# A change to a kernel

A Trainium2 kernel in raw Bass. Each change is traced through the code before it is run; then its result is given, and at the end why.

## The inputs

From the reference program:

~~~python
kernel_name = 'mk_decoder_preln_d1_seqx_r8_9c7a1d'
~~~

The reference program's inputs, by name, type and shape:

~~~text
x: float32 [4, 512, 128]
ctx_768: float32 [4, 32, 96]
L0_attn_W_q: float32 [128, 128]
L0_attn_W_dkv: float32 [128, 32]
L0_attn_W_uk: float32 [32, 128]
L0_attn_W_uv: float32 [32, 128]
L0_attn_W_o: float32 [128, 128]
L0_attn_ln_gamma: float32 [32]
L0_attn_ln_beta: float32 [32]
L0_xattn_Wq: float32 [128, 512]
L0_xattn_Wk: float32 [96, 512]
L0_xattn_Wv: float32 [96, 512]
L0_xattn_Wo: float32 [512, 128]
L0_xattn_bo: float32 [128]
L0_ffn_w_gate: float32 [352, 128]
L0_ffn_w_up: float32 [352, 128]
L0_ffn_w_down: float32 [128, 352]
~~~

## The kernel

This version passes the check below. Parts that the changes do not touch are left out, as marked.

~~~python
import concourse.bass as bass
from concourse import mybir
from contextlib import ExitStack
B, S, DM = 4, 512, 128
P = 128
NT = S // P
H, HD = 16, 8
LAT = 32
NG, GH = 4, 4
XH, XD, XK, CW = 8, 64, 32, 96
XI = XH * XD
FF = 352
BLK = 16
FFB = FF // BLK
WALL = 3 * P + 3 * P + FF
R = 2
EPS = 1e-5
SCALE = float(HD) ** -0.5
XSCALE = float(XD) ** -0.5
ROUND = 1.5 * 2.0 ** 22
BIT_DOWN = 1.0 - 2.0 ** -24
NEG = -1.0e30
SPLIT = 6 * HD
Q_PARTS = [(0, 3), (0, 2), (0, 1)]
K_PARTS = [(0, 0, 0), (1, 1), (2,)]
OFF = [0, 512, 1024, 896]
def decoder_layer(nc, x, ctx_768, L0_attn_W_q, L0_attn_W_dkv, L0_attn_W_uk, L0_attn_W_uv, L0_attn_W_o,
# ... lines 28 to 30 left out
    ALU, ACT, AX = mybir.AluOpType, mybir.ActivationFunctionType, mybir.AxisListType
    parts_dram = nc.dram_tensor("parts_dram", (2, 6, H * HD, S), bf16).ap()
    ctx = ExitStack()
    with ctx:
        def sb(name, shape, dt=f32):
            return ctx.enter_context(nc.sbuf_tensor(name, shape, dt))
        def pb(name, cols=512, dt=f32):
            return ctx.enter_context(nc.psum_tensor(name, [P, cols], dt))
        def sem(name):
            return ctx.enter_context(nc.semaphore(name))
        wq_in = sb("wq_in", [P, DM])
        wuk_in = sb("wuk_in", [P, DM])
# ... lines 43 to 51 left out
        bo = sb("bo", [P, DM])
        cos = sb("cos", [P, S])
        sin = sb("sin", [P, S])
        context = sb("context", [B * XK, CW])
        contextT = sb("contextT", [CW, B * XK])
        kx = sb("kx", [P, 2, XI // P, B * XK])
        vx = sb("vx", [P, 2, XI // P, B * XK])
        xwqT = sb("xwqT", [P, XI // P, DM])
        xwq = sb("xwq", [P, XI])
        xwk = sb("xwk", [CW, XI])
        xwv = sb("xwv", [CW, XI])
        wraw = sb("wraw", [P, WALL])
        wnorm = sb("wnorm", [P, WALL])
        wexp = sb("wexp", [P, WALL])
        xwo = sb("xwo", [P, XI // P, DM])
        wqk = sb("wqk", [P, B, XH, XK])
        vwo = sb("vwo", [P, 2, B, DM])
        wscale = sb("wscale", [P, WALL // BLK])
# ... lines 70 to 72 left out
        ident = sb("ident", [P, P])
# ... lines 74 to 76 left out
        xin = sb("xin", [P, B, NT, DM])
# ... lines 78 to 97 left out
        nparts = sb("nparts", [P, NT, 2, GH], bf16)
        nrows = sb("nrows", [2 * GH, S], bf16)
        probs = [sb(f"probs{i}", [P, GH, 1280]) for i in range(2)]
        oT = sb("oT", [P, R, S])
        rsum = sb("rsum", [P, R, NT * GH])
        att = sb("att", [P, R, NT, H, HD])
        attT = sb("attT", [P, R, P])
        x1 = sb("x1", [P, R, DM])
        x1b = sb("x1b", [P, R, DM])
        stats2 = sb("stats2", [P, R, 6])
        mv2 = sb("mv2", [P, R, 2])
        var2 = sb("var2", [P, R])
        rstd2 = sb("rstd2", [P, R])
        xn2 = sb("xn2", [P, R, DM])
        xn2T = sb("xn2T", [P, R, P])
        xmax = sb("xmax", [P, R, XH])
        xsh = sb("xsh", [P, R, XH, XK])
        xexp = sb("xexp", [P, R, XH, XK])
        xden = sb("xden", [P, R, XH])
        xrden = sb("xrden", [P, R, XH])
        xprob = sb("xprob", [P, R, XH * XK])
        xprobT = sb("xprobT", [P, R, 2 * P])
        x2 = sb("x2", [P, R, DM])
        stats3 = sb("stats3", [P, R, 6])
        mv3 = sb("mv3", [P, R, 2])
        var3 = sb("var3", [P, R])
        rstd3 = sb("rstd3", [P, R])
        xn3 = sb("xn3", [P, R, DM])
        scalex = sb("scalex", [P, R, DM // BLK])
        recipx = sb("recipx", [P, R, DM // BLK])
        normx = sb("normx", [P, R, DM])
        expx = sb("expx", [P, R, DM])
        dqx = sb("dqx", [P, R, DM])
        dqxT = sb("dqxT", [P, R, P])
        tanh = sb("tanh", [P, R, FF])
        gated = sb("gated", [P, R, FF])
        hid = sb("hid", [P, R, FF])
        scaleh = sb("scaleh", [P, R, FFB])
        reciph = sb("reciph", [P, R, FFB])
        dqhT = sb("dqhT", [P, R, 3 * P])
        outr = sb("outr", [P, NT, DM])
        stp = [pb(f"stp{i}") for i in range(3)]
        mxp = [pb(f"mxp{i}") for i in range(2)]
        pvp = pb("pvp")
        misc = [pb(f"misc{i}") for i in range(2)]
        names = """consts_ready zeros_ready attn_w_loaded ffn_w_loaded xattn_w_loaded
            w_turned w_max w_scale w_recip w_norm w_clamp w_exp w_sum w_round w_dq w_tr w_evac
            set_mm set_evac stats1_d mv1_d var1_d rstd1_d xn_d xnT_mm xnT_d lat_mm lat_d statsl_d mvl_d varl_d
            rstdl_d latn_d latT_mm latT_d rope_mm turned_d roped_d high_d rest_d mid_d low_d v_mm va_d
# ... lines 147 to 156 left out
        def wait(eng, name, value):
            if not isinstance(value, int):
                eng.wait_ge(s[name], value)
                eng.nop(nofuse=True)
            elif value > 0:
                eng.wait_ge(s[name], value)
        def blocks(ap):
            return ap.rearrange("p (a c) -> p a c", c=BLK)
        def spread(ap, n):
            return ap.unsqueeze(2).to_broadcast([P, ap.shape[1], n])
        block = ctx.enter_context(nc.Block())
        def in_range(k):
            return 0 <= k < NSLOT
        @block.sync
        def _(sp):
            def load_x(b):
                sp.dma_start(xin[:, b, :, :], x[b].rearrange("(t p) n -> p t n", p=P)).then_inc(x_loaded[b], 16)
# ... lines 174 to 201 left out
            def store(k):
                wait(sp, "outr_d", k + 1)
                b, t = k // NT, k % NT
                sp.dma_start(out0[b, t * P:(t + 1) * P, :], outr[:, t, :]).then_inc(stored[t], 16)
# ... lines 206 to 219 left out
            sp.dma_start(wraw[:, 6 * P:WALL], L0_ffn_w_down).then_inc(s["ffn_w_loaded"], 16)
            for b in range(1, B):
                load_x(b)
            for n in range(-1, NSLOT + 8):
                b, g = n // NG, n % NG
                if in_range(n - 8):
                    store(n - 8)
                if g == 0 and 0 < b < B:
                    load_stacks(b, 1)
                if g == 2 and 0 <= b < B - 1:
# ... lines 230 to 237 left out
        def _(pool):
# ... lines 239 to 257 left out
                g.tensor_tensor(rstd[:, sl], var[:, sl], halfneg[:, sl], ALU.pow).then_inc(s["rstd" + name], 1)
# ... lines 259 to 280 left out
            def stage_a(k, u):
                r = k % R
                if u == 5:
                    rstd_of(mv2, var2, rstd2, "2_d", slice(r, r + 1), k)
                    wait(pool, "x1_d", k + 1)
                    wait(pool, "x2_d", k - R + 1)
                    g.tensor_tensor(x1b[:, r, :], x1[:, r, :], bo[:, :], ALU.add).then_inc(s["x1b_d"], 1)
            def stage_b(k, u):
                r = k % R
                if u == 4:
                    wait(pool, "xrden_d", k + 1)
                    wait(pool, "xprobT_mm", k - R + 1)
                    g.tensor_tensor(xprob[:, r, :].rearrange("p (h k) -> p h k", k=XK), xexp[:, r, :, :],
                                    spread(xrden[:, r, :], XK), ALU.mult).then_inc(s["xprob_d"], 1)
                if u == 7:
                    rstd_of(mv3, var3, rstd3, "3_d", slice(r, r + 1), k)
                if u == 9:
                    wait(pool, "recipx_d", k + 1)
                    wait(pool, "dqx_d", k - R + 1)
                    g.tensor_tensor(blocks(normx[:, r, :]), blocks(xn3[:, r, :]), spread(recipx[:, r, :], BLK),
                                    ALU.mult).then_inc(s["normx_d"], 1)
# ... lines 302 to 306 left out
            def stage_c(k, u):
                r = k % R
                if u == 0:
                    wait(pool, "dqxT_mm", k - R + 1)
                    finish_fp4(normx[:, r, :], expx[:, r, :], scalex[:, r, :], dqx[:, r, :], "sumx_d", "roundx_d",
                               "dqx_d", k)
                if u == 5:
                    wait(pool, "reciph_d", k + 1)
                    g.tensor_tensor(blocks(tanh[:, r, :]), blocks(hid[:, r, :]), spread(reciph[:, r, :], BLK),
                                    ALU.mult).then_inc(s["normh_d"], 1)
                if u == 7:
                    finish_fp4(tanh[:, r, :], gated[:, r, :], scaleh[:, r, :], hid[:, r, :], "sumh_d", "roundh_d",
                               "dqh_d", k)
# ... lines 320 to 352 left out
                project(0, *k)
            g.memset(kx[:, :, :, :], 0.0)
            g.memset(vx[:, :, :, :], 0.0).then_inc(s["consts_ready"], 1)
            for n in range(NSLOT + 8):
                b, g_ = n // NG, n % NG
                for u in range(10):
                    if in_range(n - 7):
                        stage_c(n - 7, u)
                    if in_range(n - 5):
                        stage_a(n - 5, u)
                    if in_range(n - 6):
                        stage_b(n - 6, u)
                    if b < B - 1:
                        project(b + 1, g_, u)
                    if b == 0:
# ... lines 368 to 371 left out
        def _(act):
            def copy(dst, src, scale=1.0):
                return nc.scalar.activation(dst, src, ACT.Copy, scale=scale)
# ... lines 375 to 456 left out
            def max_rows(n):
                act.wait_ge(s["nrows_mm"], n + 1)
                wait(act, "nrows_placed", 16 * n)
                copy(nrows[:, :], misc[1][0:2 * GH, 0:S // 2].bitcast(bf16)).then_inc(s["nrows_d"], 1)
            def values_out(n):
                act.wait_ge(s["pv_mm"], n + 1)
                wait(act, "oTT_mm", n - 1)
                copy(oT[:, n % R, :], pvp[:, :]).then_inc(s["oT_d"], 1)
            def stage_a(k, u):
                r = k % R
                if u == 2:
                    act.wait_ge(s["attT_mm"], k + 1)
                    wait(act, "o_mm", k - R + 1)
                    copy(attT[:, r, :], misc[0][:, 0:P]).then_inc(s["attT_d"], 1)
                if u == 8:
                    act.wait_ge(s["xn2T_mm"], k + 1)
                    wait(act, "sim_mm", k - R + 1)
                    copy(xn2T[:, r, :], misc[0][:, 0:P]).then_inc(s["xn2T_d"], 1)
            def stage_b(k, u):
                r = k % R
                if u == 2:
                    act.wait_ge(s["xsh_d"], k + 1)
                    wait(act, "xprob_d", k - R + 1)
                    nc.scalar.activation(xexp[:, r, :, :], xsh[:, r, :, :], ACT.Exp).then_inc(s["xexp_d"], 1)
                if u == 5:
                    act.wait_ge(s["xprobT_mm"], k + 1)
                    wait(act, "xo_mm", k - R + 1)
                    copy(xprobT[:, r, :], misc[0][:, 0:2 * P]).then_inc(s["xprobT_d"], 1)
            def stage_c(k, u):
                r = k % R
                if u == 2:
                    act.wait_ge(s["dqxT_mm"], k + 1)
                    wait(act, "up_mm", k - R + 1)
                    copy(dqxT[:, r, :], misc[1][:, 0:P]).then_inc(s["dqxT_d"], 1)
                if u == 3:
                    act.wait_ge(s["gate_mm"], k + 1)
                    wait(act, "dqh_d", k - R + 1)
                    nc.scalar.activation(tanh[:, r, :], misc[1][:, 0:FF], ACT.Tanh, scale=0.5)\
                        .then_inc(s["tanh_d"], 1)
                if u == 9:
                    act.wait_ge(s["dqhT_mm"], k + 1)
                    wait(act, "down_mm", k - R + 1)
                    copy(dqhT[:, r, 0:2 * P], misc[1][:, 0:2 * P])
                    copy(dqhT[0:FF - 2 * P, r, 2 * P:3 * P], misc[1][0:FF - 2 * P, 2 * P:3 * P])\
                        .then_inc(s["dqhT_d"], 1)
            act.wait_ge(s["attn_w_loaded"], 16 * 9)
            act.wait_ge(s["consts_ready"], 2)
# ... lines 504 to 507 left out
            project(0, 1, 9)
            project(0, 2, 1)
            max_rows(0)
            for n in range(NSLOT + 8):
                b, g = n // NG, n % NG
                for u in range(10):
                    if in_range(n - 7):
                        stage_c(n - 7, u)
                    if in_range(n - 5):
                        stage_a(n - 5, u)
                    if in_range(n - 6):
                        stage_b(n - 6, u)
                    if b < B - 1:
                        project(b + 1, g, u)
                    if 0 < b < B and (g, u) == (0, 9):
# ... lines 523 to 533 left out
        @block.vector
        def _(dve):
            v = nc.vector
            def row_stats(src, stats, mv, name, tiles, n):
                for t in tiles:
                    last = v.bn_stats(stats[:, t, :], src[:, t, :])
                last.then_inc(s["stats" + name], 1)
                wait(dve, "stats" + name, n + 1)
                for t in tiles:
                    last = v.bn_aggr(mv[:, t, :], stats[:, t, :])
                last.then_inc(s["mv" + name], 1)
            def norm_rows(src, dst, mv, rstd, name, tiles, n, done):
                wait(dve, "rstd" + name, n + 1)
                for t in tiles:
                    last = v.tensor_scalar(dst[:, t, :], src[:, t, :], mv[:, t, 0:1], rstd[:, t:t + 1],
                                           ALU.subtract, ALU.mult)
                last.then_inc(s[done], 1)
            def block_scale(src, scale, recip, max_name, scale_name, recip_name, n):
# ... lines 552 to 601 left out
            def max_unit(n, m):
                dve.wait_ge(s["mx_mm"], 12 * n + m + 1)
                if m == 0:
                    wait(dve, "nlow_d", n)
                i, h, k = MAX_UNITS[m]
                w = P * (i + 1)
                v.tensor_reduce(nmax[:, i, h:h + k], mxp[m % 2][:, 0:k * w].rearrange("p (h w) -> p h w", h=k),
                                axis=AX.X, op=ALU.max, negate=True).then_inc(s["nmax_d"], 1)
# ... lines 610 to 616 left out
            def normalise(n):
                b, g = n // NG, n % NG
                dve.wait_ge(s["oTT_mm"], n + 1)
                o = misc[0][:, :].rearrange("p (t h c) -> p t h c", t=NT, c=32)
                v.reciprocal(rsum[:, n % R, :].rearrange("p (t h) -> p t h", t=NT), o[:, :, :, HD])\
                    .then_inc(s["rsum_d"], 1)
                dve.wait_ge(s["rsum_d"], n + 1)
                wait(dve, "attT_mm", NT * (b - 1))
                total = rsum[:, n % R, :].rearrange("p (t h) -> p t h", t=NT).unsqueeze(3)
                v.tensor_tensor(att[:, b % R, :, GH * g:GH * g + GH, :], o[:, :, :, 0:HD],
                                total.to_broadcast([P, NT, GH, HD]), ALU.mult).then_inc(s["att_d"], 1)
            def stage_a(k, u):
                r = k % R
                if u == 4:
                    dve.wait_ge(s["o_mm"], k + 1)
                    wait(dve, "x1b_d", k - R + 1)
                    v.tensor_tensor(x1[:, r, :], misc[0][:, 0:DM], xin[:, k // NT, k % NT, :], ALU.add)\
                        .then_inc(s["x1_d"], 1)
                    dve.wait_ge(s["x1_d"], k + 1)
                    row_stats(x1, stats2, mv2, "2_d", [r], k)
                if u == 6:
                    wait(dve, "xn2T_mm", k - R + 1)
                    norm_rows(x1, xn2, mv2, rstd2, "2_d", [r], k, "xn2_d")
            def stage_b(k, u):
                r = k % R
                if u == 1:
                    dve.wait_ge(s["sim_mm"], k + 1)
                    sim = misc[0][:, 0:XH * XK].rearrange("p (h k) -> p h k", k=XK)
                    v.tensor_reduce(xmax[:, r, :], sim, axis=AX.X, op=ALU.max).then_inc(s["xmax_d"], 1)
                    dve.wait_ge(s["xmax_d"], k + 1)
                    wait(dve, "xexp_d", k - R + 1)
# ... lines 648 to 655 left out
                if u == 7:
                    dve.wait_ge(s["xo_mm"], k + 1)
                    dve.wait_ge(s["x1b_d"], k + 1)
                    wait(dve, "outr_d", k - R + 1)
                    v.tensor_tensor(x2[:, r, :], misc[0][:, 0:DM], x1b[:, r, :], ALU.add).then_inc(s["x2_d"], 1)
                    dve.wait_ge(s["x2_d"], k + 1)
                    row_stats(x2, stats3, mv3, "3_d", [r], k)
                if u == 9:
                    wait(dve, "normx_d", k - R + 1)
                    norm_rows(x2, xn3, mv3, rstd3, "3_d", [r], k, "xn3_d")
                    wait(dve, "xn3_d", k + 1)
                    wait(dve, "dqx_d", k - R + 1)
                    block_scale(xn3[:, r, :], scalex[:, r, :], recipx[:, r, :], "maxx_d", "scalex_d", "recipx_d", k)
            def stage_c(k, u):
# ... lines 670 to 673 left out
                if u == 4:
                    dve.wait_ge(s["tanh_d"], k + 1)
                    wait(dve, "roundh_d", k - R + 1)
                    v.scalar_tensor_tensor(gated[:, r, :], tanh[:, r, :], 1.0, misc[1][:, 0:FF], ALU.add, ALU.mult)\
                        .then_inc(s["gated_d"], 1)
                if u == 5:
                    dve.wait_ge(s["up_mm"], k + 1)
                    wait(dve, "dqhT_mm", k - R + 1)
                    v.scalar_tensor_tensor(hid[:, r, :], gated[:, r, :], 0.5, misc[1][:, 0:FF], ALU.mult, ALU.mult)\
                        .then_inc(s["hid_d"], 1)
                    dve.wait_ge(s["hid_d"], k + 1)
                    wait(dve, "dqh_d", k - R + 1)
# ... lines 686 to 688 left out
            def stage_d(k, u):
                if u == 0:
                    dve.wait_ge(s["down_mm"], k + 1)
                    if k >= NT:
                        dve.wait_ge(stored[k % NT], 16 * (k // NT))
                    v.tensor_tensor(outr[:, k % NT, :], misc[1][:, 0:DM], x2[:, k % R, :], ALU.add)\
                        .then_inc(s["outr_d"], 1)
            project(0, 0, 0)
            project(0, 0, 2)
# ... lines 698 to 701 left out
            for m in range(12):
                max_unit(0, m)
            max_parts(0)
            for n in range(NSLOT + 8):
                b, g = n // NG, n % NG
                for u in range(10):
                    if in_range(n - 8):
                        stage_d(n - 8, u)
                    if in_range(n - 7):
                        stage_c(n - 7, u)
                    if in_range(n - 2) and u == 0:
                        normalise(n - 2)
                    if in_range(n - 5):
                        stage_a(n - 5, u)
                    if in_range(n - 6):
                        stage_b(n - 6, u)
                    if b < B - 1:
                        project(b + 1, g, u)
                    if b == 0:
# ... lines 721 to 726 left out
        @block.tensor
        def _(pe):
            mm, tr = nc.tensor.matmul, nc.tensor.transpose
            reader = [None, None]
            def claim(bank, name, count):
                if reader[bank]:
                    wait(pe, *reader[bank])
                reader[bank] = (name, count)
                return misc[bank]
            def project(b, g, u):
                if (g, u) == (0, 4):
                    pe.wait_ge(s["xn_d"], b + 1)
# ... lines 739 to 806 left out
            def max_unit(n, m):
                b, g = n // NG, n % NG
                if m == 0 and g in (0, 2):
                    pe.wait_ge(s["k_half" + str(g // 2)], 16 * (b + 1))
                    pe.wait_ge(s["q_half" + str(g // 2)], 16 * (b + 1))
                wait(pe, "nmax_d", 12 * n + m - 1)
                i, h0, k = MAX_UNITS[m]
                w = P * (i + 1)
                for h in range(h0, h0 + k):
                    bank = mxp[m % 2][:, (h - h0) * w:(h - h0 + 1) * w]
                    hh = GH * g + h
                    mm(bank, qs[0:SPLIT, hh, i * P:(i + 1) * P], ks[0:SPLIT, hh, 0:w], start=True, stop=False)
                    last = mm(bank[:, i * P:w], identb[:, :], causal[:, :], start=False, stop=True)
                last.then_inc(s["mx_mm"], 1)
            def max_rows(n):
                pe.wait_ge(s["nlow_d"], n + 1)
                m = claim(1, "nrows_d", n + 1)[0:2 * GH, 0:S // 2].bitcast(bf16)
                for t in range(NT):
                    last = tr(m[:, t * P:(t + 1) * P], nparts[:, t, :, :].rearrange("p a h -> p (a h)"),
                              identb[:, :])
                last.then_inc(s["nrows_mm"], 1)
# ... lines 828 to 853 left out
            def values_turned(n):
                pe.wait_ge(s["oT_d"], n + 1)
                m = claim(0, "att_d", n + 1)
                for t in range(NT):
                    last = tr(m[:, t * P:(t + 1) * P], oT[:, n % R, t * P:(t + 1) * P], ident[:, :])
                last.then_inc(s["oTT_mm"], 1)
            def stage_a(k, u):
                r, b, t = k % R, k // NT, k % NT
                if u == 2:
                    pe.wait_ge(s["att_d"], NG * (b + 1))
                    m = claim(0, "attT_d", k + 1)
                    tr(m[:, 0:P], att[:, b % R, t, :, :].rearrange("p h d -> p (h d)"), ident[:, :])\
                        .then_inc(s["attT_mm"], 1)
                if u == 4:
                    pe.wait_ge(s["attT_d"], k + 1)
                    m = claim(0, "x1_d", k + 1)
                    mm(m[:, 0:DM], attT[:, r, :], wo[:, :], start=True, stop=True).then_inc(s["o_mm"], 1)
                if u == 8:
                    pe.wait_ge(s["xn2_d"], k + 1)
                    m = claim(0, "xn2T_d", k + 1)
                    tr(m[:, 0:P], xn2[:, r, :], ident[:, :]).then_inc(s["xn2T_mm"], 1)
            def stage_b(k, u):
                r, b = k % R, k // NT
                if u == 1:
                    pe.wait_ge(s["xn2T_d"], k + 1)
                    m = claim(0, "xsh_d", k + 1)
                    mm(m[:, 0:XH * XK], xn2T[:, r, :], wqk[:, b, :, :].rearrange("p h k -> p (h k)"),
                       start=True, stop=True).then_inc(s["sim_mm"], 1)
                if u == 5:
                    pe.wait_ge(s["xprob_d"], k + 1)
                    m = claim(0, "xprobT_d", k + 1)
                    for c in range(2):
                        last = tr(m[:, c * P:(c + 1) * P], xprob[:, r, c * P:(c + 1) * P], ident[:, :])
                    last.then_inc(s["xprobT_mm"], 1)
                if u == 7:
                    pe.wait_ge(s["xprobT_d"], k + 1)
                    m = claim(0, "x2_d", k + 1)
                    for c in range(2):
                        last = mm(m[:, 0:DM], xprobT[:, r, c * P:(c + 1) * P], vwo[:, c, b, :],
                                  start=(c == 0), stop=(c == 1))
                    last.then_inc(s["xo_mm"], 1)
            def stage_c(k, u):
                r = k % R
                if u == 2:
                    pe.wait_ge(s["dqx_d"], k + 1)
                    m = claim(1, "dqxT_d", k + 1)
                    tr(m[:, 0:P], dqx[:, r, :], ident[:, :]).then_inc(s["dqxT_mm"], 1)
                if u == 3:
                    pe.wait_ge(s["dqxT_d"], k + 1)
                    m = claim(1, "gated_d", k + 1)
                    mm(m[:, 0:FF], dqxT[:, r, :], wguT[:, 0, :], start=True, stop=True).then_inc(s["gate_mm"], 1)
                if u == 5:
                    m = claim(1, "hid_d", k + 1)
                    mm(m[:, 0:FF], dqxT[:, r, :], wguT[:, 1, :], start=True, stop=True).then_inc(s["up_mm"], 1)
                if u == 9:
                    pe.wait_ge(s["dqh_d"], k + 1)
                    m = claim(1, "dqhT_d", k + 1)
                    for c in range(3):
                        w = min(P, FF - c * P)
                        last = tr(m[0:w, c * P:(c + 1) * P], hid[:, r, c * P:c * P + w], ident[:, :])
                    last.then_inc(s["dqhT_mm"], 1)
            def stage_d(k, u):
                if u == 0:
                    pe.wait_ge(s["dqhT_d"], k + 1)
                    m = claim(1, "outr_d", k + 1)
                    for c in range(3):
                        w = min(P, FF - c * P)
                        last = mm(m[:, 0:DM], dqhT[0:w, k % R, c * P:(c + 1) * P], wdT[0:w, c, :],
                                  start=(c == 0), stop=(c == 2))
                    last.then_inc(s["down_mm"], 1)
# ... lines 924 to 931 left out
            for m in range(12):
                max_unit(0, m)
            max_rows(0)
            for n in range(NSLOT + 8):
                b, g = n // NG, n % NG
                for u in range(10):
                    if in_range(n):
                        score_unit(n, u)
                    if in_range(n - 8):
                        stage_d(n - 8, u)
                    if in_range(n - 7):
                        stage_c(n - 7, u)
                    if in_range(n - 2) and u == 0:
                        values_turned(n - 2)
                    if in_range(n - 5):
                        stage_a(n - 5, u)
                    if in_range(n - 6):
                        stage_b(n - 6, u)
                    if b < B - 1:
                        project(b + 1, g, u)
                    if 0 < b < B and (g, u) == (0, 9):
# ... lines 953 to 960 left out
                    if in_range(n - 1) and u in (1, 3, 5, 7):
                        values(n - 1, u // 2)
NSLOT = B * NG
MAX_STEPS = [(0, 1), (2,), (3, 4), (5,), (6, 7), (8,), (9, 10), (11,), (), ()]
SET_UP = [(0, 0), (0, 1), (0, 2), (0, 5), (0, 7), (0, 8), (1, 0), (1, 1), (2, 0), (2, 2), (2, 5)]
MAX_UNITS = [(3, 0, 1), (3, 1, 1), (3, 2, 1), (3, 3, 1), (2, 0, 1), (2, 1, 1), (2, 2, 1), (2, 3, 1),
             (1, 0, 2), (1, 2, 2), (0, 0, 2), (0, 2, 2)]
_INS = ['x', 'ctx_768', 'L0_attn_W_q', 'L0_attn_W_dkv', 'L0_attn_W_uk', 'L0_attn_W_uv', 'L0_attn_W_o',
# ... lines 969 to 977 left out
def kernel(**inputs):
# ... lines 979 to 985 left out
    for name, a in [(n, inputs[n]) for n in _INS] + [("rope_cos", cos), ("rope_sin", sin)]:
        a = _np.ascontiguousarray(a)
        arrays[f"in_{name}"] = a
        args[name] = nc.dram_tensor(f"in_{name}", a.shape, _mybir.dt.from_np(a.dtype), kind="ExternalInput").ap()
    args["out0"] = nc.dram_tensor("out_0", (B, S, DM), _mybir.dt.float32, kind="ExternalOutput").ap()
# ... lines 991 to 994 left out
~~~

## The check

Each version is built for the chip and then run in the instruction-level simulator with its race detector on. The run must end, and the outputs must be finite and agree with the reference within bounds. A version can fail by a data race, a semaphore race, a deadlock, NaN or inf, wrong values, a read of memory that it has not written, or a refusal by the build. The simulator fills memory that was never written with NaN and refuses most reads of bytes that still belong to an earlier tile.

## Change 1, to the kernel above

~~~diff
--- before.py
+++ after.py
@@ -13,7 +13,9 @@
 BLK = 16
 FFB = FF // BLK
 WALL = 3 * P + 3 * P + FF
-R = 2
+R = 4
+RX = R + 1
+G2 = 2
 EPS = 1e-5
 SCALE = float(HD) ** -0.5
 XSCALE = float(XD) ** -0.5
@@ -36,6 +38,25 @@
             return ctx.enter_context(nc.sbuf_tensor(name, shape, dt))
         def pb(name, cols=512, dt=f32):
             return ctx.enter_context(nc.psum_tensor(name, [P, cols], dt))
+        space = sb("space", [P, SPACE])
+        used = {"early": 0, "late": 0}
+        def carve(user, shape):
+            size = 1
+            for d in shape[1:]:
+                size *= d
+            at = used[user]
+            used[user] += size
+            assert used[user] <= SPACE
+            ap = space[0:shape[0], at:at + size]
+            if len(shape) == 3:
+                return ap.rearrange("p (a b) -> p a b", a=shape[1])
+            if len(shape) == 4:
+                return ap.rearrange("p (a b c) -> p a b c", a=shape[1], b=shape[2])
+            return ap
+        def early(shape):
+            return carve("early", shape)
+        def late(shape):
+            return carve("late", shape)
         def sem(name):
             return ctx.enter_context(nc.semaphore(name))
         wq_in = sb("wq_in", [P, DM])
@@ -52,18 +73,18 @@
         bo = sb("bo", [P, DM])
         cos = sb("cos", [P, S])
         sin = sb("sin", [P, S])
-        context = sb("context", [B * XK, CW])
-        contextT = sb("contextT", [CW, B * XK])
-        kx = sb("kx", [P, 2, XI // P, B * XK])
-        vx = sb("vx", [P, 2, XI // P, B * XK])
-        xwqT = sb("xwqT", [P, XI // P, DM])
-        xwq = sb("xwq", [P, XI])
-        xwk = sb("xwk", [CW, XI])
-        xwv = sb("xwv", [CW, XI])
-        wraw = sb("wraw", [P, WALL])
-        wnorm = sb("wnorm", [P, WALL])
-        wexp = sb("wexp", [P, WALL])
-        xwo = sb("xwo", [P, XI // P, DM])
+        context = early([B * XK, CW])
+        contextT = early([CW, B * XK])
+        kx = early([P, 2, XI // P, B * XK])
+        vx = early([P, 2, XI // P, B * XK])
+        xwqT = early([P, XI // P, DM])
+        xwq = early([P, XI])
+        xwk = early([CW, XI])
+        xwv = early([CW, XI])
+        wraw = early([P, WALL])
+        wnorm = early([P, WALL])
+        wexp = early([P, WALL])
+        xwo = early([P, XI // P, DM])
         wqk = sb("wqk", [P, B, XH, XK])
         vwo = sb("vwo", [P, 2, B, DM])
         wscale = sb("wscale", [P, WALL // BLK])
@@ -98,48 +119,51 @@
         nparts = sb("nparts", [P, NT, 2, GH], bf16)
         nrows = sb("nrows", [2 * GH, S], bf16)
         probs = [sb(f"probs{i}", [P, GH, 1280]) for i in range(2)]
-        oT = sb("oT", [P, R, S])
-        rsum = sb("rsum", [P, R, NT * GH])
-        att = sb("att", [P, R, NT, H, HD])
-        attT = sb("attT", [P, R, P])
-        x1 = sb("x1", [P, R, DM])
-        x1b = sb("x1b", [P, R, DM])
+        oT = sb("oT", [P, G2, S])
+        rsum = sb("rsum", [P, G2, NT * GH])
+        att = sb("att", [P, G2, NT, H, HD])
+        attT = late([P, R, P])
+        x1 = late([P, R, DM])
+        x1b = late([P, RX, DM])
         stats2 = sb("stats2", [P, R, 6])
         mv2 = sb("mv2", [P, R, 2])
         var2 = sb("var2", [P, R])
         rstd2 = sb("rstd2", [P, R])
-        xn2 = sb("xn2", [P, R, DM])
-        xn2T = sb("xn2T", [P, R, P])
+        xn2 = late([P, R, DM])
+        xn2T = late([P, R, P])
         xmax = sb("xmax", [P, R, XH])
-        xsh = sb("xsh", [P, R, XH, XK])
-        xexp = sb("xexp", [P, R, XH, XK])
+        xsh = late([P, R, XH, XK])
+        xexp = late([P, R, XH, XK])
         xden = sb("xden", [P, R, XH])
         xrden = sb("xrden", [P, R, XH])
-        xprob = sb("xprob", [P, R, XH * XK])
-        xprobT = sb("xprobT", [P, R, 2 * P])
-        x2 = sb("x2", [P, R, DM])
+        xprob = late([P, R, XH * XK])
+        xprobT = late([P, R, 2 * P])
+        x2 = late([P, RX, DM])
         stats3 = sb("stats3", [P, R, 6])
         mv3 = sb("mv3", [P, R, 2])
         var3 = sb("var3", [P, R])
         rstd3 = sb("rstd3", [P, R])
-        xn3 = sb("xn3", [P, R, DM])
+        xn3 = late([P, R, DM])
         scalex = sb("scalex", [P, R, DM // BLK])
         recipx = sb("recipx", [P, R, DM // BLK])
-        normx = sb("normx", [P, R, DM])
-        expx = sb("expx", [P, R, DM])
-        dqx = sb("dqx", [P, R, DM])
-        dqxT = sb("dqxT", [P, R, P])
-        tanh = sb("tanh", [P, R, FF])
-        gated = sb("gated", [P, R, FF])
-        hid = sb("hid", [P, R, FF])
+        normx = late([P, R, DM])
+        expx = late([P, R, DM])
+        dqx = late([P, R, DM])
+        dqxT = late([P, R, P])
+        tanh = late([P, R, FF])
+        gated = late([P, R, FF])
+        hid = late([P, R, FF])
         scaleh = sb("scaleh", [P, R, FFB])
         reciph = sb("reciph", [P, R, FFB])
-        dqhT = sb("dqhT", [P, R, 3 * P])
+        dqhT = late([P, R, 3 * P])
         outr = sb("outr", [P, NT, DM])
         stp = [pb(f"stp{i}") for i in range(3)]
         mxp = [pb(f"mxp{i}") for i in range(2)]
         pvp = pb("pvp")
         misc = [pb(f"misc{i}") for i in range(2)]
+        banks = misc + stp + mxp
+        def bank_of(k, side):
+            return side if k < LAST else 2 + k % NT
         names = """consts_ready zeros_ready attn_w_loaded ffn_w_loaded xattn_w_loaded
             w_turned w_max w_scale w_recip w_norm w_clamp w_exp w_sum w_round w_dq w_tr w_evac
             set_mm set_evac stats1_d mv1_d var1_d rstd1_d xn_d xnT_mm xnT_d lat_mm lat_d statsl_d mvl_d varl_d
@@ -167,6 +191,10 @@
         block = ctx.enter_context(nc.Block())
         def in_range(k):
             return 0 <= k < NSLOT
+        def lot(k):
+            if k == LAST:
+                return range(k, k + NT)
+            return [k] if 0 <= k < LAST else []
         @block.sync
         def _(sp):
             def load_x(b):
@@ -220,10 +248,10 @@
             sp.dma_start(wraw[:, 6 * P:WALL], L0_ffn_w_down).then_inc(s["ffn_w_loaded"], 16)
             for b in range(1, B):
                 load_x(b)
-            for n in range(-1, NSLOT + 8):
+            for n in range(-1, NSLOT + 5):
                 b, g = n // NG, n % NG
-                if in_range(n - 8):
-                    store(n - 8)
+                for k in lot(n - 8):
+                    store(k)
                 if g == 0 and 0 < b < B:
                     load_stacks(b, 1)
                 if g == 2 and 0 <= b < B - 1:
@@ -283,8 +311,8 @@
                 if u == 5:
                     rstd_of(mv2, var2, rstd2, "2_d", slice(r, r + 1), k)
                     wait(pool, "x1_d", k + 1)
-                    wait(pool, "x2_d", k - R + 1)
-                    g.tensor_tensor(x1b[:, r, :], x1[:, r, :], bo[:, :], ALU.add).then_inc(s["x1b_d"], 1)
+                    wait(pool, "x2_d", k - RX + 1)
+                    g.tensor_tensor(x1b[:, k % RX, :], x1[:, r, :], bo[:, :], ALU.add).then_inc(s["x1b_d"], 1)
             def stage_b(k, u):
                 r = k % R
                 if u == 4:
@@ -353,15 +381,15 @@
                 project(0, *k)
             g.memset(kx[:, :, :, :], 0.0)
             g.memset(vx[:, :, :, :], 0.0).then_inc(s["consts_ready"], 1)
-            for n in range(NSLOT + 8):
+            for n in range(NSLOT + 5):
                 b, g_ = n // NG, n % NG
                 for u in range(10):
-                    if in_range(n - 7):
-                        stage_c(n - 7, u)
-                    if in_range(n - 5):
-                        stage_a(n - 5, u)
-                    if in_range(n - 6):
-                        stage_b(n - 6, u)
+                    for k in lot(n - 7):
+                        stage_c(k, u)
+                    for k in lot(n - 5):
+                        stage_a(k, u)
+                    for k in lot(n - 6):
+                        stage_b(k, u)
                     if b < B - 1:
                         project(b + 1, g_, u)
                     if b == 0:
@@ -461,17 +489,17 @@
             def values_out(n):
                 act.wait_ge(s["pv_mm"], n + 1)
                 wait(act, "oTT_mm", n - 1)
-                copy(oT[:, n % R, :], pvp[:, :]).then_inc(s["oT_d"], 1)
+                copy(oT[:, n % G2, :], pvp[:, :]).then_inc(s["oT_d"], 1)
             def stage_a(k, u):
                 r = k % R
                 if u == 2:
                     act.wait_ge(s["attT_mm"], k + 1)
                     wait(act, "o_mm", k - R + 1)
-                    copy(attT[:, r, :], misc[0][:, 0:P]).then_inc(s["attT_d"], 1)
+                    copy(attT[:, r, :], banks[bank_of(k, 0)][:, 0:P]).then_inc(s["attT_d"], 1)
                 if u == 8:
                     act.wait_ge(s["xn2T_mm"], k + 1)
                     wait(act, "sim_mm", k - R + 1)
-                    copy(xn2T[:, r, :], misc[0][:, 0:P]).then_inc(s["xn2T_d"], 1)
+                    copy(xn2T[:, r, :], banks[bank_of(k, 0)][:, 0:P]).then_inc(s["xn2T_d"], 1)
             def stage_b(k, u):
                 r = k % R
                 if u == 2:
@@ -481,23 +509,23 @@
                 if u == 5:
                     act.wait_ge(s["xprobT_mm"], k + 1)
                     wait(act, "xo_mm", k - R + 1)
-                    copy(xprobT[:, r, :], misc[0][:, 0:2 * P]).then_inc(s["xprobT_d"], 1)
+                    copy(xprobT[:, r, :], banks[bank_of(k, 0)][:, 0:2 * P]).then_inc(s["xprobT_d"], 1)
             def stage_c(k, u):
                 r = k % R
                 if u == 2:
                     act.wait_ge(s["dqxT_mm"], k + 1)
                     wait(act, "up_mm", k - R + 1)
-                    copy(dqxT[:, r, :], misc[1][:, 0:P]).then_inc(s["dqxT_d"], 1)
+                    copy(dqxT[:, r, :], banks[bank_of(k, 1)][:, 0:P]).then_inc(s["dqxT_d"], 1)
                 if u == 3:
                     act.wait_ge(s["gate_mm"], k + 1)
                     wait(act, "dqh_d", k - R + 1)
-                    nc.scalar.activation(tanh[:, r, :], misc[1][:, 0:FF], ACT.Tanh, scale=0.5)\
+                    nc.scalar.activation(tanh[:, r, :], banks[bank_of(k, 1)][:, 0:FF], ACT.Tanh, scale=0.5)\
                         .then_inc(s["tanh_d"], 1)
                 if u == 9:
                     act.wait_ge(s["dqhT_mm"], k + 1)
                     wait(act, "down_mm", k - R + 1)
-                    copy(dqhT[:, r, 0:2 * P], misc[1][:, 0:2 * P])
-                    copy(dqhT[0:FF - 2 * P, r, 2 * P:3 * P], misc[1][0:FF - 2 * P, 2 * P:3 * P])\
+                    copy(dqhT[:, r, 0:2 * P], banks[bank_of(k, 1)][:, 0:2 * P])
+                    copy(dqhT[0:FF - 2 * P, r, 2 * P:3 * P], banks[bank_of(k, 1)][0:FF - 2 * P, 2 * P:3 * P])\
                         .then_inc(s["dqhT_d"], 1)
             act.wait_ge(s["attn_w_loaded"], 16 * 9)
             act.wait_ge(s["consts_ready"], 2)
@@ -508,15 +536,15 @@
             project(0, 1, 9)
             project(0, 2, 1)
             max_rows(0)
-            for n in range(NSLOT + 8):
+            for n in range(NSLOT + 5):
                 b, g = n // NG, n % NG
                 for u in range(10):
-                    if in_range(n - 7):
-                        stage_c(n - 7, u)
-                    if in_range(n - 5):
-                        stage_a(n - 5, u)
-                    if in_range(n - 6):
-                        stage_b(n - 6, u)
+                    for k in lot(n - 7):
+                        stage_c(k, u)
+                    for k in lot(n - 5):
+                        stage_a(k, u)
+                    for k in lot(n - 6):
+                        stage_b(k, u)
                     if b < B - 1:
                         project(b + 1, g, u)
                     if 0 < b < B and (g, u) == (0, 9):
@@ -534,18 +562,18 @@
         @block.vector
         def _(dve):
             v = nc.vector
-            def row_stats(src, stats, mv, name, tiles, n):
-                for t in tiles:
-                    last = v.bn_stats(stats[:, t, :], src[:, t, :])
+            def row_stats(src, stats, mv, name, tiles, n, places=None):
+                for t, at in zip(tiles, places or tiles):
+                    last = v.bn_stats(stats[:, t, :], src[:, at, :])
                 last.then_inc(s["stats" + name], 1)
                 wait(dve, "stats" + name, n + 1)
                 for t in tiles:
                     last = v.bn_aggr(mv[:, t, :], stats[:, t, :])
                 last.then_inc(s["mv" + name], 1)
-            def norm_rows(src, dst, mv, rstd, name, tiles, n, done):
+            def norm_rows(src, dst, mv, rstd, name, tiles, n, done, places=None):
                 wait(dve, "rstd" + name, n + 1)
-                for t in tiles:
-                    last = v.tensor_scalar(dst[:, t, :], src[:, t, :], mv[:, t, 0:1], rstd[:, t:t + 1],
+                for t, at in zip(tiles, places or tiles):
+                    last = v.tensor_scalar(dst[:, t, :], src[:, at, :], mv[:, t, 0:1], rstd[:, t:t + 1],
                                            ALU.subtract, ALU.mult)
                 last.then_inc(s[done], 1)
             def block_scale(src, scale, recip, max_name, scale_name, recip_name, n):
@@ -618,19 +646,19 @@
                 b, g = n // NG, n % NG
                 dve.wait_ge(s["oTT_mm"], n + 1)
                 o = misc[0][:, :].rearrange("p (t h c) -> p t h c", t=NT, c=32)
-                v.reciprocal(rsum[:, n % R, :].rearrange("p (t h) -> p t h", t=NT), o[:, :, :, HD])\
+                v.reciprocal(rsum[:, n % G2, :].rearrange("p (t h) -> p t h", t=NT), o[:, :, :, HD])\
                     .then_inc(s["rsum_d"], 1)
                 dve.wait_ge(s["rsum_d"], n + 1)
                 wait(dve, "attT_mm", NT * (b - 1))
-                total = rsum[:, n % R, :].rearrange("p (t h) -> p t h", t=NT).unsqueeze(3)
-                v.tensor_tensor(att[:, b % R, :, GH * g:GH * g + GH, :], o[:, :, :, 0:HD],
+                total = rsum[:, n % G2, :].rearrange("p (t h) -> p t h", t=NT).unsqueeze(3)
+                v.tensor_tensor(att[:, b % G2, :, GH * g:GH * g + GH, :], o[:, :, :, 0:HD],
                                 total.to_broadcast([P, NT, GH, HD]), ALU.mult).then_inc(s["att_d"], 1)
             def stage_a(k, u):
                 r = k % R
                 if u == 4:
                     dve.wait_ge(s["o_mm"], k + 1)
                     wait(dve, "x1b_d", k - R + 1)
-                    v.tensor_tensor(x1[:, r, :], misc[0][:, 0:DM], xin[:, k // NT, k % NT, :], ALU.add)\
+                    v.tensor_tensor(x1[:, r, :], banks[bank_of(k, 0)][:, 0:DM], xin[:, k // NT, k % NT, :], ALU.add)\
                         .then_inc(s["x1_d"], 1)
                     dve.wait_ge(s["x1_d"], k + 1)
                     row_stats(x1, stats2, mv2, "2_d", [r], k)
@@ -641,7 +669,7 @@
                 r = k % R
                 if u == 1:
                     dve.wait_ge(s["sim_mm"], k + 1)
-                    sim = misc[0][:, 0:XH * XK].rearrange("p (h k) -> p h k", k=XK)
+                    sim = banks[bank_of(k, 0)][:, 0:XH * XK].rearrange("p (h k) -> p h k", k=XK)
                     v.tensor_reduce(xmax[:, r, :], sim, axis=AX.X, op=ALU.max).then_inc(s["xmax_d"], 1)
                     dve.wait_ge(s["xmax_d"], k + 1)
                     wait(dve, "xexp_d", k - R + 1)
@@ -656,13 +684,13 @@
                 if u == 7:
                     dve.wait_ge(s["xo_mm"], k + 1)
                     dve.wait_ge(s["x1b_d"], k + 1)
-                    wait(dve, "outr_d", k - R + 1)
-                    v.tensor_tensor(x2[:, r, :], misc[0][:, 0:DM], x1b[:, r, :], ALU.add).then_inc(s["x2_d"], 1)
+                    wait(dve, "outr_d", k - RX + 1)
+                    v.tensor_tensor(x2[:, k % RX, :], banks[bank_of(k, 0)][:, 0:DM], x1b[:, k % RX, :], ALU.add).then_inc(s["x2_d"], 1)
                     dve.wait_ge(s["x2_d"], k + 1)
-                    row_stats(x2, stats3, mv3, "3_d", [r], k)
+                    row_stats(x2, stats3, mv3, "3_d", [r], k, [k % RX])
                 if u == 9:
                     wait(dve, "normx_d", k - R + 1)
-                    norm_rows(x2, xn3, mv3, rstd3, "3_d", [r], k, "xn3_d")
+                    norm_rows(x2, xn3, mv3, rstd3, "3_d", [r], k, "xn3_d", [k % RX])
                     wait(dve, "xn3_d", k + 1)
                     wait(dve, "dqx_d", k - R + 1)
                     block_scale(xn3[:, r, :], scalex[:, r, :], recipx[:, r, :], "maxx_d", "scalex_d", "recipx_d", k)
@@ -674,12 +702,12 @@
                 if u == 4:
                     dve.wait_ge(s["tanh_d"], k + 1)
                     wait(dve, "roundh_d", k - R + 1)
-                    v.scalar_tensor_tensor(gated[:, r, :], tanh[:, r, :], 1.0, misc[1][:, 0:FF], ALU.add, ALU.mult)\
+                    v.scalar_tensor_tensor(gated[:, r, :], tanh[:, r, :], 1.0, banks[bank_of(k, 1)][:, 0:FF], ALU.add, ALU.mult)\
                         .then_inc(s["gated_d"], 1)
                 if u == 5:
                     dve.wait_ge(s["up_mm"], k + 1)
                     wait(dve, "dqhT_mm", k - R + 1)
-                    v.scalar_tensor_tensor(hid[:, r, :], gated[:, r, :], 0.5, misc[1][:, 0:FF], ALU.mult, ALU.mult)\
+                    v.scalar_tensor_tensor(hid[:, r, :], gated[:, r, :], 0.5, banks[bank_of(k, 1)][:, 0:FF], ALU.mult, ALU.mult)\
                         .then_inc(s["hid_d"], 1)
                     dve.wait_ge(s["hid_d"], k + 1)
                     wait(dve, "dqh_d", k - R + 1)
@@ -691,7 +719,7 @@
                     dve.wait_ge(s["down_mm"], k + 1)
                     if k >= NT:
                         dve.wait_ge(stored[k % NT], 16 * (k // NT))
-                    v.tensor_tensor(outr[:, k % NT, :], misc[1][:, 0:DM], x2[:, k % R, :], ALU.add)\
+                    v.tensor_tensor(outr[:, k % NT, :], banks[bank_of(k, 1)][:, 0:DM], x2[:, k % RX, :], ALU.add)\
                         .then_inc(s["outr_d"], 1)
             project(0, 0, 0)
             project(0, 0, 2)
@@ -702,19 +730,19 @@
             for m in range(12):
                 max_unit(0, m)
             max_parts(0)
-            for n in range(NSLOT + 8):
+            for n in range(NSLOT + 5):
                 b, g = n // NG, n % NG
                 for u in range(10):
-                    if in_range(n - 8):
-                        stage_d(n - 8, u)
-                    if in_range(n - 7):
-                        stage_c(n - 7, u)
+                    for k in lot(n - 8):
+                        stage_d(k, u)
+                    for k in lot(n - 7):
+                        stage_c(k, u)
                     if in_range(n - 2) and u == 0:
                         normalise(n - 2)
-                    if in_range(n - 5):
-                        stage_a(n - 5, u)
-                    if in_range(n - 6):
-                        stage_b(n - 6, u)
+                    for k in lot(n - 5):
+                        stage_a(k, u)
+                    for k in lot(n - 6):
+                        stage_b(k, u)
                     if b < B - 1:
                         project(b + 1, g, u)
                     if b == 0:
@@ -727,12 +755,12 @@
         @block.tensor
         def _(pe):
             mm, tr = nc.tensor.matmul, nc.tensor.transpose
-            reader = [None, None]
+            reader = [None, None] + 3 * [("probs_d", 10 * NSLOT)] + 2 * [("nmax_d", 12 * NSLOT)]
             def claim(bank, name, count):
                 if reader[bank]:
                     wait(pe, *reader[bank])
                 reader[bank] = (name, count)
-                return misc[bank]
+                return banks[bank]
             def project(b, g, u):
                 if (g, u) == (0, 4):
                     pe.wait_ge(s["xn_d"], b + 1)
@@ -855,39 +883,39 @@
                 pe.wait_ge(s["oT_d"], n + 1)
                 m = claim(0, "att_d", n + 1)
                 for t in range(NT):
-                    last = tr(m[:, t * P:(t + 1) * P], oT[:, n % R, t * P:(t + 1) * P], ident[:, :])
+                    last = tr(m[:, t * P:(t + 1) * P], oT[:, n % G2, t * P:(t + 1) * P], ident[:, :])
                 last.then_inc(s["oTT_mm"], 1)
             def stage_a(k, u):
                 r, b, t = k % R, k // NT, k % NT
                 if u == 2:
                     pe.wait_ge(s["att_d"], NG * (b + 1))
-                    m = claim(0, "attT_d", k + 1)
-                    tr(m[:, 0:P], att[:, b % R, t, :, :].rearrange("p h d -> p (h d)"), ident[:, :])\
+                    m = claim(bank_of(k, 0), "attT_d", k + 1)
+                    tr(m[:, 0:P], att[:, b % G2, t, :, :].rearrange("p h d -> p (h d)"), ident[:, :])\
                         .then_inc(s["attT_mm"], 1)
                 if u == 4:
                     pe.wait_ge(s["attT_d"], k + 1)
-                    m = claim(0, "x1_d", k + 1)
+                    m = claim(bank_of(k, 0), "x1_d", k + 1)
                     mm(m[:, 0:DM], attT[:, r, :], wo[:, :], start=True, stop=True).then_inc(s["o_mm"], 1)
                 if u == 8:
                     pe.wait_ge(s["xn2_d"], k + 1)
-                    m = claim(0, "xn2T_d", k + 1)
+                    m = claim(bank_of(k, 0), "xn2T_d", k + 1)
                     tr(m[:, 0:P], xn2[:, r, :], ident[:, :]).then_inc(s["xn2T_mm"], 1)
             def stage_b(k, u):
                 r, b = k % R, k // NT
                 if u == 1:
                     pe.wait_ge(s["xn2T_d"], k + 1)
-                    m = claim(0, "xsh_d", k + 1)
+                    m = claim(bank_of(k, 0), "xsh_d", k + 1)
                     mm(m[:, 0:XH * XK], xn2T[:, r, :], wqk[:, b, :, :].rearrange("p h k -> p (h k)"),
                        start=True, stop=True).then_inc(s["sim_mm"], 1)
                 if u == 5:
                     pe.wait_ge(s["xprob_d"], k + 1)
-                    m = claim(0, "xprobT_d", k + 1)
+                    m = claim(bank_of(k, 0), "xprobT_d", k + 1)
                     for c in range(2):
                         last = tr(m[:, c * P:(c + 1) * P], xprob[:, r, c * P:(c + 1) * P], ident[:, :])
                     last.then_inc(s["xprobT_mm"], 1)
                 if u == 7:
                     pe.wait_ge(s["xprobT_d"], k + 1)
-                    m = claim(0, "x2_d", k + 1)
+                    m = claim(bank_of(k, 0), "x2_d", k + 1)
                     for c in range(2):
                         last = mm(m[:, 0:DM], xprobT[:, r, c * P:(c + 1) * P], vwo[:, c, b, :],
                                   start=(c == 0), stop=(c == 1))
@@ -896,18 +924,18 @@
                 r = k % R
                 if u == 2:
                     pe.wait_ge(s["dqx_d"], k + 1)
-                    m = claim(1, "dqxT_d", k + 1)
+                    m = claim(bank_of(k, 1), "dqxT_d", k + 1)
                     tr(m[:, 0:P], dqx[:, r, :], ident[:, :]).then_inc(s["dqxT_mm"], 1)
                 if u == 3:
                     pe.wait_ge(s["dqxT_d"], k + 1)
-                    m = claim(1, "gated_d", k + 1)
+                    m = claim(bank_of(k, 1), "gated_d", k + 1)
                     mm(m[:, 0:FF], dqxT[:, r, :], wguT[:, 0, :], start=True, stop=True).then_inc(s["gate_mm"], 1)
                 if u == 5:
-                    m = claim(1, "hid_d", k + 1)
+                    m = claim(bank_of(k, 1), "hid_d", k + 1)
                     mm(m[:, 0:FF], dqxT[:, r, :], wguT[:, 1, :], start=True, stop=True).then_inc(s["up_mm"], 1)
                 if u == 9:
                     pe.wait_ge(s["dqh_d"], k + 1)
-                    m = claim(1, "dqhT_d", k + 1)
+                    m = claim(bank_of(k, 1), "dqhT_d", k + 1)
                     for c in range(3):
                         w = min(P, FF - c * P)
                         last = tr(m[0:w, c * P:(c + 1) * P], hid[:, r, c * P:c * P + w], ident[:, :])
@@ -915,7 +943,7 @@
             def stage_d(k, u):
                 if u == 0:
                     pe.wait_ge(s["dqhT_d"], k + 1)
-                    m = claim(1, "outr_d", k + 1)
+                    m = claim(bank_of(k, 1), "outr_d", k + 1)
                     for c in range(3):
                         w = min(P, FF - c * P)
                         last = mm(m[:, 0:DM], dqhT[0:w, k % R, c * P:(c + 1) * P], wdT[0:w, c, :],
@@ -932,21 +960,21 @@
             for m in range(12):
                 max_unit(0, m)
             max_rows(0)
-            for n in range(NSLOT + 8):
+            for n in range(NSLOT + 5):
                 b, g = n // NG, n % NG
                 for u in range(10):
                     if in_range(n):
                         score_unit(n, u)
-                    if in_range(n - 8):
-                        stage_d(n - 8, u)
-                    if in_range(n - 7):
-                        stage_c(n - 7, u)
+                    for k in lot(n - 8):
+                        stage_d(k, u)
+                    for k in lot(n - 7):
+                        stage_c(k, u)
                     if in_range(n - 2) and u == 0:
                         values_turned(n - 2)
-                    if in_range(n - 5):
-                        stage_a(n - 5, u)
-                    if in_range(n - 6):
-                        stage_b(n - 6, u)
+                    for k in lot(n - 5):
+                        stage_a(k, u)
+                    for k in lot(n - 6):
+                        stage_b(k, u)
                     if b < B - 1:
                         project(b + 1, g, u)
                     if 0 < b < B and (g, u) == (0, 9):
@@ -961,6 +989,8 @@
                     if in_range(n - 1) and u in (1, 3, 5, 7):
                         values(n - 1, u // 2)
 NSLOT = B * NG
+LAST = (B - 1) * NT
+SPACE = 2 * RX * P + R * (9 * P + 4 * XH * XK + 3 * FF + 3 * P)
 MAX_STEPS = [(0, 1), (2,), (3, 4), (5,), (6, 7), (8,), (9, 10), (11,), (), ()]
 SET_UP = [(0, 0), (0, 1), (0, 2), (0, 5), (0, 7), (0, 8), (1, 0), (1, 1), (2, 0), (2, 2), (2, 5)]
 MAX_UNITS = [(3, 0, 1), (3, 1, 1), (3, 2, 1), (3, 3, 1), (2, 0, 1), (2, 1, 1), (2, 2, 1), (2, 3, 1),
~~~

### Trace

1. The hunks, in order.
- Constants: `R` 2→4, new `RX = 5`, `G2 = 2`.
- New SBUF tensor `space` [128, SPACE], carved twice from offset 0 by `early` and `late`.
- `context` … `xwo` move to `early`. The row-tile buffers move to `late`. `oT`, `rsum`, `att` keep depth 2 through `G2`. `x1b`, `x2` get depth 5.
- `banks = misc + stp + mxp` (7 entries), and `bank_of`.
- `lot(k)`: one tile below 12, tiles 12..15 together at 12, nothing above.
- SP, Pool, ACT, DVE, PE loops: `NSLOT + 8`→`NSLOT + 5`, stages called over `lot`.
- Pool `x1b`, DVE `x2`: index `k % RX`, waits on `k - RX + 1`.
- ACT and DVE reads of `misc` become `banks[bank_of(...)]`. `row_stats` and `norm_rows` get `places`.
- PE `reader` gets five seeds, and the stage claims use `bank_of`.
- `LAST = 12`, and `SPACE`.

2. Carve sizes, in fp32 columns. Early: 96+128+1024+1024+512+512+512+512+1120+1120+1120+512 = 8192. Late: nine [R,128] buffers (`attT`, `x1`, `xn2`, `xn2T`, `xn3`, `normx`, `expx`, `dqx`, `dqxT`), four of 256, three of 352, one of 384, each times 4, is 4·(1152+1024+1056+384) = 14464. Two [RX,128] buffers add 1280. The total is 15744, exactly `SPACE`, so `assert used[user] <= SPACE` holds.

3. SBUF growth. Before: 32768 bytes early and 2·3872·4 = 30976 late, 63744 together. Now `space` is 62976 bytes. The small `sb` tensors (stats, mv, var, rstd, xmax, xden, xrden, scales, recips) hold 104 floats per slot, so two more slots add 832 bytes. The net is +64 bytes per partition; growth is small and the hidden allocations prevent a full total.

4. Loop end. `lot(n - 5)` gives 12..15 at n = 17, `lot(n - 6)` at n = 18, `lot(n - 7)` at n = 19, `lot(n - 8)` at n = 20. `range(NSLOT + 5)` ends at n = 20. For n = 18, `lot(13)` is empty, so no tile runs twice. `values(15)` is at n = 16 and `normalise(15)` at n = 17, u = 0, before stage_a's u = 2 wait `att_d` ≥ 16. SP stores 12..15 at n = 20. All 16 tiles pass through each stage once.

5. Do late writes land on early data still in use? Early ranges: context 0–96, contextT –224, kx –1248, vx –2272, xwqT –2784, xwq –3296, xwk –3808, xwv –4320, wraw –5440, wnorm –6560, wexp –7680, xwo –8192. Late: attT 0–512, x1 –1024, x1b –1664, xn2 –2176, xn2T –2688, xsh –3712, xexp –4736, xprob –5760, xprobT –6784, x2 –7424, xn3 –7936, normx –8448. The first late write is ACT's attT[0] at n = 5, u = 2, after `attT_mm` ≥ 1.

6. Pool's and DVE's set-up calls sit in the loops' `if b == 0` part, and `SET_UP` ends at n = 2; the bodies (`set_up`, `turned_weights`) are left out. On PE the n = 5 transpose follows every n ≤ 3 set-up matmul, and the Trainium skill's tensor-engine page says matmuls start and complete in program order. The `attT_mm` increment therefore also covers earlier PE reads of kx, vx, the x-weights and the turned FFN weights. Engines that prepared those operands did so before PE used them. Each later late writer (DVE x1 after `o_mm`, Pool x1b after `x1_d`, DVE xsh after `sim_mm`, ACT xexp after `xsh_d`) hangs from PE work at n ≥ 5. Printed lines show no early use after n = 3; the bodies remain a residual risk.

7. Is anything late live before that? `g.memset(kx...)` runs before the loop and precedes every late write by the same chain. Nothing reads a late tile before its writer: each reader waits its `_d` or `_mm` count k+1.

8. x1b ring. At n = 17, u = 5, Pool writes k = 12..15 to slots 2, 3, 4, 0, with waits `x2_d` ≥ 8, 9, 10, 11. Tile 11 (slot 1) is still unread until DVE's stage_b(11) at u = 7, and its slot is not touched. A wait for tile 11 would have deadlocked with the u = 7 consumer; `k - RX + 1` asks at most for tile 10, done at n = 16.

9. x2 ring. At n = 18, u = 7, k = 15 writes slot 0, last used by tile 10, and waits `outr_d` ≥ 11, supplied by stage_d(10) on DVE at n = 18, u = 0. Tile 11 in slot 1 is read by stage_d at n = 19 and is spared. Statistics go `row_stats(x2, ..., [r], k, [k % RX])`: source place 5-deep, destination 4-deep, matching the buffers.

10. The x2 wait is looser than the 4-deep mv3 ring: does DVE overwrite mv3[3] of tile 11 for k = 15 before Pool read it? DVE's `norm_rows` of tile 11 (n = 17, u = 9) waited `rstd3_d` ≥ 12, which Pool increments after reading those statistics. DVE is a strict FIFO, so the wait precedes n = 18. Closed by that earlier wait.

11. Other depth-4 waits, for k = 15 (tile 11 must be done): x1 needs `x1b_d` ≥ 12 (n = 16); xn2 needs `xn2T_mm` ≥ 12 (n = 16, u = 8); xn2T at n = 17, u = 8 needs `sim_mm` ≥ 12 (n = 17, u = 1); xexp at n = 18 needs `xprob_d` ≥ 12 (n = 17); xprobT needs `xo_mm` ≥ 12 (n = 17, u = 7); xn3 at n = 18, u = 9 needs `normx_d` ≥ 12 (n = 17, u = 9) and scalex there needs `dqx_d` ≥ 12 (n = 18, u = 0). All producers stand earlier in every queue. Within a lot all engines go by u, then k, and the stages keep one relative order, so no crossing wait arises.

12. PSUM. Tiles 12..15 use banks 2..5: stp0, stp1, stp2, mxp0. Scores end at n = 15. The first claim of bank 2 waits `("probs_d", 160)`. Per head the causal width is 128·(1+2+3+4) = 1280 columns, ×4 heads / 512 = 10 units, and `score_unit(n, u)` runs u = 0..9; 16 slots give 160 if `exp_unit` (left out) increments once per unit. Bank 5 waits `nmax_d` ≥ 192; DVE increments it once per `max_unit`, 12 per slot, which PE's own wait `12 * n + m - 1` confirms.

13. Same bank for both sides in the last lot: stages a, b, c, d run at n = 17, 18, 19, 20. Each claim waits the bank's previous reader of the same tile, e.g. stage_c's first claim waits `x2_d` ≥ k+1. Readers use the same `bank_of(k, side)`. For tile 11, stage_b at n = 17 claims bank 0 behind `values_turned(15)`'s `att_d` 16, which DVE reaches at u = 0. No two engines meet in a bank.

14. Legality. Pool touches only SBUF. Banks are full 2 KiB fp32, and FF = 352 and 3·128 = 384 columns fit. Carved views start on 4-byte boundaries and step partitions in dim 0 only. `halfneg[:, sl]` is now sliced to column 3; its allocation is left out.

15. Group buffers. `att[:, b % G2]` with `attT_mm` ≥ NT·(b−1) = 8 for b = 3: tile 7's transpose is at n = 12, normalise(12) at n = 14. `oT` depth 2 still matches `wait(act, "oTT_mm", n - 1)`.

16. Weighing. No printed line gives a race or a cycle. The riskiest new access is late data written over the set-up region, beginning with ACT's attT on context and kx, closed by `act.wait_ge(s["attT_mm"], k + 1)` together with PE order. Next is the seed `probs_d` 160, supported by the ten-unit count. The forecast is that the version passes, with residual doubt from the left-out set-up bodies.

Verdict before the run: it passes the check (chance of passing: 83 in 100).

### Result

The version passed the check.

## Why change 1 passed

A near version deadlocked:

~~~text
DeadlockException: Deadlock detected!
simulate(): machine quiescent with 10 timeline(s) still parked — deadlock:
  Core 0: DVE waits for an instruction of its own.
  Core 0: DVE is stuck at I-3403 (TensorTensor, kernel.py:687): outr_d (Sem221) is 11 and must be >= 12. DVE I-3450 (TensorTensor, kernel.py:721) would add 1, but comes 28 instructions after this wait, on the same engine; 4 more instructions would add to it.
  Core 0: ACT is stuck at I-1763 (EventSemaphore, just before kernel.py:401): dqxT_mm (Sem202) is 12 and must be >= 13. PE I-5967 (Matmult, kernel.py:927) would add 1, but comes 1 instruction after I-5966, where PE is stuck; 3 more instructions would add to it.
[cut]
~~~

From that version to this one (the hunks that bear on the fault; 2 others are left out):

~~~diff
--- before.py
+++ after.py
@@ -15,4 +15,5 @@
 WALL = 3 * P + 3 * P + FF
 R = 4
+RX = R + 1
 G2 = 2
 EPS = 1e-5
@@ -138,5 +139,5 @@
         xprob = late([P, R, XH * XK])
         xprobT = late([P, R, 2 * P])
-        x2 = late([P, R, DM])
+        x2 = late([P, RX, DM])
         stats3 = sb("stats3", [P, R, 6])
         mv3 = sb("mv3", [P, R, 2])
@@ -562,7 +563,7 @@
         def _(dve):
             v = nc.vector
-            def row_stats(src, stats, mv, name, tiles, n):
-                for t in tiles:
-                    last = v.bn_stats(stats[:, t, :], src[:, t, :])
+            def row_stats(src, stats, mv, name, tiles, n, places=None):
+                for t, at in zip(tiles, places or tiles):
+                    last = v.bn_stats(stats[:, t, :], src[:, at, :])
                 last.then_inc(s["stats" + name], 1)
                 wait(dve, "stats" + name, n + 1)
@@ -570,8 +571,8 @@
                     last = v.bn_aggr(mv[:, t, :], stats[:, t, :])
                 last.then_inc(s["mv" + name], 1)
-            def norm_rows(src, dst, mv, rstd, name, tiles, n, done):
+            def norm_rows(src, dst, mv, rstd, name, tiles, n, done, places=None):
                 wait(dve, "rstd" + name, n + 1)
-                for t in tiles:
-                    last = v.tensor_scalar(dst[:, t, :], src[:, t, :], mv[:, t, 0:1], rstd[:, t:t + 1],
+                for t, at in zip(tiles, places or tiles):
+                    last = v.tensor_scalar(dst[:, t, :], src[:, at, :], mv[:, t, 0:1], rstd[:, t:t + 1],
                                            ALU.subtract, ALU.mult)
                 last.then_inc(s[done], 1)
@@ -684,11 +685,11 @@
                     dve.wait_ge(s["xo_mm"], k + 1)
                     dve.wait_ge(s["x1b_d"], k + 1)
-                    wait(dve, "outr_d", k - R + 1)
-                    v.tensor_tensor(x2[:, r, :], banks[bank_of(k, 0)][:, 0:DM], x1b[:, r, :], ALU.add).then_inc(s["x2_d"], 1)
+                    wait(dve, "outr_d", k - RX + 1)
+                    v.tensor_tensor(x2[:, k % RX, :], banks[bank_of(k, 0)][:, 0:DM], x1b[:, k % RX, :], ALU.add).then_inc(s["x2_d"], 1)
                     dve.wait_ge(s["x2_d"], k + 1)
-                    row_stats(x2, stats3, mv3, "3_d", [r], k)
+                    row_stats(x2, stats3, mv3, "3_d", [r], k, [k % RX])
                 if u == 9:
                     wait(dve, "normx_d", k - R + 1)
-                    norm_rows(x2, xn3, mv3, rstd3, "3_d", [r], k, "xn3_d")
+                    norm_rows(x2, xn3, mv3, rstd3, "3_d", [r], k, "xn3_d", [k % RX])
                     wait(dve, "xn3_d", k + 1)
                     wait(dve, "dqx_d", k - R + 1)
@@ -719,5 +720,5 @@
                     if k >= NT:
                         dve.wait_ge(stored[k % NT], 16 * (k // NT))
-                    v.tensor_tensor(outr[:, k % NT, :], banks[bank_of(k, 1)][:, 0:DM], x2[:, k % R, :], ALU.add)\
+                    v.tensor_tensor(outr[:, k % NT, :], banks[bank_of(k, 1)][:, 0:DM], x2[:, k % RX, :], ALU.add)\
                         .then_inc(s["outr_d"], 1)
             project(0, 0, 0)
@@ -990,5 +991,5 @@
 NSLOT = B * NG
 LAST = (B - 1) * NT
-SPACE = R * (11 * P + 4 * XH * XK + 3 * FF + 3 * P)
+SPACE = 2 * RX * P + R * (9 * P + 4 * XH * XK + 3 * FF + 3 * P)
 MAX_STEPS = [(0, 1), (2,), (3, 4), (5,), (6, 7), (8,), (9, 10), (11,), (), ()]
 SET_UP = [(0, 0), (0, 1), (0, 2), (0, 5), (0, 7), (0, 8), (1, 0), (1, 1), (2, 0), (2, 2), (2, 5)]
~~~

The tightest place is the `x2` ring once tiles 12 to 15 run together. At n = 18, u = 7, DVE writes `x2` for tile 15 after `wait(dve, "outr_d", k - RX + 1)`, which asks for 11. `stage_d(10)` on DVE at n = 18, u = 0 has already made that 11. Slot 15 % 5 = 0 last held tile 10. Tile 11, still needed by `stage_d(11)` at n = 19, sits in slot 1.

The near version had four slots and `wait(dve, "outr_d", k - R + 1)`, so tile 15 asked for 12. Its message says that `outr_d` is 11 and must be >= 12, and that the next increment, I-3450, comes 28 instructions later on the same engine. That is tile 11's `outr` add, queued behind the wait. The four further increments are tiles 12 to 15. ACT stuck on `dqxT_mm` >= 13 (tile 12) likely follows from DVE's stop.

The rule comes from the code and the message: an in-order engine cannot pass a wait whose only supplier stands later in its own queue. The fifth slot, with matching indices in the `x2` write, its reads and `stage_d`, lets the wait be lowered without overwriting tile 11.

On a chip. No chip run of this version is shown, and a pass in the simulator leaves that open.

The trace in hindsight. The forecast was right. Step 9 decided it: `outr_d` >= 11, tile 11 spared in slot 1.

Step 8 is false in "A wait for tile 11 would have deadlocked with the u = 7 consumer". The near version had that wait, `x2_d` >= 12 on Pool. DVE could still reach tile 11's add: Pool issues `xprob` for tile 11 at u = 4 and `rstd_of` for tile 15 before the wait, and `x1b_d` >= 12 was met at n = 16. The message confirms it: DVE's stop at the `outr_d` wait comes after `x1b_d` >= 16.

Step 6 rested on the left-out set-up bodies and step 12 on the `probs_d` count in `exp_unit`; the pass settles both doubts for the simulator, and the SBUF fit of step 3.

To carry over. When several tiles of a software pipeline are run together, take the last tile of the group and check that no ring-reuse wait has its only supplier later in the waiting engine's own queue; where one has, see that ring depth, wait count and every index changed together.
